# A change to a kernel

A Trainium2 kernel in Tile for eight cores. Each change is traced through the code before it is run; then its result is given, and at the end why.

## The inputs

From the reference program:

~~~python
kernel_name = 'mk_conv_seq_d1_conv_nhwc128_r2_d59a15'
~~~

The reference program's inputs, by name, type and shape, before any split over the cores:

~~~text
x: bfloat16 [32, 32, 32, 64]
L0_conv_ln1_g: bfloat16 [64]
L0_conv_ln1_b: bfloat16 [64]
L0_conv_qkv_w: bfloat16 [64, 192]
L0_conv_qkv_b: bfloat16 [192]
L0_conv_proj_w: bfloat16 [64, 64]
L0_conv_proj_b: bfloat16 [64]
L0_conv_rpb: bfloat16 [225, 4]
L0_conv_ln2_g: bfloat16 [64]
L0_conv_ln2_b: bfloat16 [64]
L0_conv_fc1_w: bfloat16 [64, 256]
L0_conv_fc1_b: bfloat16 [256]
L0_conv_fc2_w: bfloat16 [256, 64]
L0_conv_fc2_b: bfloat16 [64]
~~~

## The kernel

This version passes the check below.

~~~python
import functools
import ml_dtypes
import numpy as np
from concourse import bass, mybir
from concourse.libnrt import (
    PhysicalAddress,
    get_dma_mask_from_physical,
    logical_to_physical_core_id,
)
BF = mybir.dt.bfloat16
F32 = mybir.dt.float32
I32 = mybir.dt.int32
AF = mybir.ActivationFunctionType
ALU = mybir.AluOpType
AX = mybir.AxisListType
ENG = mybir.EngineType
ORDER = """
bn0b DVE; bn0a DVE; c0 DVE; pw0 ACT; wg POOL; W S 1 1; pv_ PE 0; pc PE 1; bv ACT; xn0 POOL; wqk ACT; pt PE 2;
bn1b DVE; pq PE 3; bn1a DVE; wv ACT; tr0 PE 0; qb ACT; c1 DVE; tab ACT; pw1 ACT; xt0 DVE; tabm POOL; W S 1 3;
q0 PE 1; xn1 DVE; m01 ACT; k0 PE 3; v0 PE 2; ke0 ACT; bn2b DVE; bn2a DVE; W S 1 1; tr1 PE 0; xt1 DVE;
W S 1 2; pb PE 3; m00 ACT; k1 PE 0; bfin ACT; qx0 X2; c2 DVE; pw2 ACT; ve0 DVE; q1 PE 1; xn2 POOL; qe1 ACT;
s01 PE 0; ke1 DVE; e01 ACT; bn3a DVE; v1 PE 3; m11 DVE; s00 PE 1; tr2 PE 2; m10 DVE; s11 PE 0; e00 ACT;
bn3b DVE; xt2 DVE; xb0 POOL; k2 PE 0; c3 DVE; pw3 ACT; ve1 DVE; pv0 PE 1 2; xn3 POOL; ke2 DVE; e11 ACT;
on0 DVE; q2 PE 3; qe2 ACT; s10 PE 1; tr3 PE 0; w1g POOL; m21 DVE; v2 PE 3; e10 ACT; xt3 DVE; m20 POOL;
ot0 PE 1; p1 PE 2; oc0 DVE; ve2 ACT; pv1 PE 0 1; w1c ACT; xb2 POOL; v3 PE 3; q3 PE 2; on1 DVE; s21 PE 0;
ve3 ACT; rs0 PE 3; qe3 ACT; xb1 POOL; ot1 PE 0; m30 DVE; e21 ACT; oc1 DVE; m31 POOL; k3 PE 1; s20 PE 1;
b20a DVE; ke3 ACT; rs1 PE 2; b20b DVE; xb3 POOL; e20 ACT; d0 DVE; s30 PE 0; b21b DVE; pv2 PE 0 1; px0 ACT;
b21a DVE; d1 DVE; xh0 DVE; e30 ACT; px1 POOL; s31 PE 1; on2 DVE; tt0 PE 3; e31 ACT; ot2 PE 0; ht0 DVE;
pv3 PE 1 3; TBL ACT; xh1 DVE; f100 PE 0; oc2 DVE; rs2 PE 2; on3 DVE; f101 PE 1; g00 ACT; b22a DVE; ot3 PE 0;
oc3 ACT; b22b DVE; tt1 PE 1; d2 DVE; rf0 PE 3; px2 POOL; fl DVE; rs3 PE 0; ht1 DVE; g01 ACT; f110 PE 0;
b23b DVE; f111 PE 1; b23a DVE; g10 ACT; flp PE 1; flc DVE; f200 PE; f201 PE; d3 DVE; xh2 DVE; g11 ACT;
rf1 PE 1; px3 POOL; tt2 PE 2; fi0 DVE; ht2 DVE; f210 PE; f211 PE; IF IF; f120 PE 0; xh3 DVE; rf2 PE 3;
g20 ACT; tt3 PE 2; fi1 DVE; ht3 DVE; f121 PE 1; g21 ACT; rf3 PE 0; f130 PE 0; f220 PE; f221 PE; g30 ACT;
fi2 DVE; f131 PE 1; f230 PE; g31 ACT; f231 PE; fi3 DVE
""".replace("\n", " ").split(";")
EPS = 1e-5
NEG = -1.0e9
def input_shard_spec():
    return {"x": (("core_a", "core_b", "hbm"), None, None, None)}
def _consts():
    ident = np.eye(128, dtype=np.float32)
    fwd = np.zeros((128, 128), np.float32)
    for cp in range(2):
        for s in range(2):
            for v in range(4):
                for r in range(8):
                    h = (8 * v + r + 4) % 32
                    fwd[(cp * 2 + s) * 32 + h, ((v * 2 + s) * 2 + cp) * 8 + r] = 1.0
    pa = np.zeros((128, 128), np.float32)
    pb = np.zeros((128, 128), np.float32)
    for u in range(2):
        for c in range(8):
            for r in range(8):
                row = u * 64 + c * 8 + r
                col = ((c % 4) * 2 + c // 4) * 2 + u
                pa[row, col * 8 + r] = 1.0
                hi = 0 if r >= 4 else 1
                pb[row, (hi * 16 + col) * 4 + r % 4] = 1.0
    dup = np.zeros((128, 128), np.float32)
    for j in range(2):
        for k in range(64):
            dup[64 * j + k, k] = dup[64 * j + k, 64 + k] = 1.0
    cen = np.zeros((128, 128), np.float32)
    for u in range(2):
        cen[64 * u:64 * u + 64, 64 * u:64 * u + 64] = np.eye(64) - 1.0 / 64
    sel = np.zeros((128, 8, 8, 8), np.float32)
    for rq in range(8):
        for c in range(8):
            for r in range(8):
                sel[(7 - c) * 15 + rq + 7 - r, rq, c, r] = 1.0
    qm = np.zeros((128, 2), np.float32)
    s = (np.arange(128) // 16) % 2
    qm[:, 0] = s == 0
    qm[:, 1] = s == 1
    mk = np.zeros((2, 8, 8, 2, 2, 8, 8), np.float32)
    i = np.arange(8) >= 4
    dif = i[:, None] != i[None, :]
    for cm in range(2):
        for rm in range(2):
            cd = dif[None, :, None, :, None] & bool(cm)
            rd = dif[None, None, :, None, :] & bool(rm)
            mk[:, :, :, cm, rm] = np.where(cd | rd, NEG, 0.0)
    return [("cen", cen), ("fwd", fwd), ("qm", qm), ("dup", dup), ("mk", mk.reshape(128, 256)),
            ("sel", sel.reshape(128, 512)), ("pa", pa), ("pb", pb), ("ident", ident)]
def kernel(tc, ins, outs):
    nc = tc.nc
    PE, DVE, ACT, POOL, SP = nc.tensor, nc.vector, nc.scalar, nc.gpsimd, nc.sync
    x = ins["x"]
    out = outs[0]
    def dram(name):
        return ins["L0_conv_" + name]
    def vec(name, pattern):
        a = dram(name)
        a = a[:, :] if len(a.shape) == 2 else a[:]
        return bass.AP(a.tensor, a.offset, pattern)
    def before(first, second):
        tc.add_manual_dep(second.ins, first.ins.name,
                          mybir.DependencyInfo(mybir.DependencyClass.NoSync, mybir.DependencyReason.DATA),
                          reason="engine order")
    with (
        tc.sbuf_pool(name="cst", bufs=1) as cst,
        tc.psum_pool(name="ps", bufs=1) as psS,
        tc.psum_pool(name="pa", bufs=1) as psA,
    ):
        parts = _consts()
        blob = np.concatenate([p for _, p in parts], axis=1).astype(ml_dtypes.bfloat16)
        cdram = nc.inline_tensor(blob, name="cdram")
        groups = [("cen", "fwd", "qm"), ("dup", "mk", "sel"), ("pa", "pb", "ident")]
        C, cdma, o = {}, [], 0
        for g in groups:
            n = sum(p.shape[1] for nm, p in parts if nm in g)
            t = cst.tile([128, n], BF, name="k_" + g[0])
            cdma.append((t, o, n))
            k = 0
            for nm, p in parts:
                if nm in g:
                    C[nm] = t[:, k:k + p.shape[1]]
                    k += p.shape[1]
            o += n
        def load_const(eng, i):
            t, o_, n_ = cdma[i]
            eng.dma_start(out=t[:], in_=cdram[:, o_:o_ + n_])
        zz = cst.tile([128, 512], BF, name="zz")
        DVE.memset(zz[:], 0.0)
        ACT.preload_act_table_set("natural_log_exp_and_others")
        xs = [cst.tile([128, 2, 4, 64], BF, name=f"xs{n}") for n in range(4)]
        xp = [cst.tile([128, 2, 4, 64], BF, name=f"xp{n}") for n in range(4)]
        qkvw = cst.tile([128, 192], BF, name="qkvw")
        colb = cst.tile([128, 4], BF, name="colb")
        rows = cst.tile([1, 512], BF, name="rows")
        T0 = cst.tile([120, 32], BF, name="T0")
        wpb = cst.tile([128, 2, 64], BF, name="wpb")
        w1 = cst.tile([128, 256], BF, name="w1")
        w2 = cst.tile([128, 2, 64], BF, name="w2")
        b2c = cst.tile([128, 64], BF, name="b2c")
        ones = cst.tile([1, 128], BF, name="ones")
        DVE.memset(ones[:], 1.0)
        eps64 = cst.tile([128, 1], F32, name="eps64")
        DVE.memset(eps64[:], 64 * EPS)
        oneb = cst.tile([128, 1], BF, name="oneb")
        DVE.memset(oneb[:], 1.0)
        mhalf = cst.tile([128, 1], F32, name="mhalf")
        DVE.memset(mhalf[:], -0.5)
        wqk = cst.tile([128, 2, 2, 2, 32], BF, name="wqk")
        DVE.memset(wqk[:], 0.0)
        wv = cst.tile([128, 2, 64], BF, name="wv")
        DVE.memset(wv[:], 0.0)
        POOL.memset(wpb[:], 0.0)
        vt = [cst.tile([128, 4, 2, 4, 17], BF, name=f"vt{n}") for n in range(4)]
        def load_xs(eng, n, cp, s):
            w0 = (8 * n + 4 + 4 * cp) % 32
            eng.dma_start(out=xs[n][64 * cp + 32 * s:64 * cp + 32 * s + 32].rearrange("p u c k -> p u (c k)"),
                          in_=x[2 * s:2 * s + 2, :, w0:w0 + 4, :].rearrange("u h w c -> h u (w c)"))
        def load_xp(eng, n, cp):
            w0 = (8 * n + 4 + 4 * cp) % 32
            eng.dma_start(out=xp[n][64 * cp:64 * cp + 64].rearrange("p s c k -> p s (c k)"),
                          in_=x[:, :, w0:w0 + 4, :].rearrange("(s u) h w c -> (u h) s (w c)", s=2))
        for cp in range(2):
            for s in range(2):
                load_xs(SP, 0, cp, s)
        POOL.dma_start(out=colb[:, 0:1], in_=vec("ln1_g", [[0, 2], [1, 64], [1, 1]]))
        POOL.dma_start(out=colb[:, 1:2], in_=vec("ln1_b", [[0, 2], [1, 64], [1, 1]]))
        POOL.dma_start(out=rows[0:1, 0:192], in_=vec("qkv_b", [[192, 1], [1, 192]]))
        POOL.dma_start(out=T0[:], in_=vec("rpb", [[4, 8], [60, 15], [1, 32]]))
        SP.dma_start(out=qkvw[:], in_=vec("qkv_w", [[0, 2], [192, 64], [1, 192]]))
        load_const(SP, 0)
        load_const(SP, 1)
        for n in (1, 2):
            for cp in range(2):
                for s in range(2):
                    load_xs(SP, n, cp, s)
        load_const(SP, 2)
        for s in range(2):
            SP.dma_start(out=wpb[64 * s:64 * s + 64, s, :], in_=dram("proj_w")[:, :])
        SP.dma_start(out=rows[0:1, 192:256], in_=vec("proj_b", [[64, 1], [1, 64]]))
        for cp in range(2):
            for s in range(2):
                load_xs(SP, 3, cp, s)
        for cp in range(2):
            load_xp(SP, 0, cp)
        SP.dma_start(out=w1[:], in_=vec("fc1_w", [[0, 2], [256, 64], [1, 256]]))
        SP.dma_start(out=colb[:, 2:3], in_=vec("ln2_g", [[0, 2], [1, 64], [1, 1]]))
        SP.dma_start(out=colb[:, 3:4], in_=vec("ln2_b", [[0, 2], [1, 64], [1, 1]]))
        SP.dma_start(out=rows[0:1, 256:512], in_=vec("fc1_b", [[256, 1], [1, 256]]))
        for n in (1, 2):
            for cp in range(2):
                load_xp(SP, n, cp)
        SP.dma_start(out=w2[:], in_=dram("fc2_w")[:, :].rearrange("(t f) c -> f t c", t=2))
        SP.dma_start(out=b2c[:], in_=vec("fc2_b", [[0, 128], [1, 64]]))
        for cp in range(2):
            load_xp(SP, 3, cp)
        for n in range(4):
            POOL.memset(vt[n][:, :, :, :, 16:17], 1.0)
        def warm(n):
            pw = psS.tile([128, 2, 512], F32, name="pw", tag="S0")
            for _ in range(n):
                PE.matmul(pw[:, 0], lhsT=zz[:, 0:128], rhs=zz[:], start=True, stop=True)
        R = {}
        def tA(slot, shape, dt, nm):
            return psA.tile(shape, dt, name=nm, tag=f"A{slot}")
        def tS(slot, shape, dt, nm):
            return psS.tile(shape, dt, name=nm, tag=f"S{slot}")
        colf = cst.tile([128, 4], F32, name="colf")
        qm = cst.tile([128, 2], F32, name="qm")
        qb = cst.tile([128, 1], F32, name="qb")
        qm4 = cst.tile([128, 2], F32, name="qm4")
        qbm = cst.tile([128, 2], F32, name="qbm")
        DIRECT = (0,)
        tab = cst.tile([128, 2, 2, 2, 64], BF, name="tab")
        wg = cst.tile([128, 192], BF, name="wg")
        bfin = cst.tile([128, 64], BF, name="bfin")
        w1g = cst.tile([128, 256], BF, name="w1g")
        w1c = cst.tile([128, 256], BF, name="w1c")
        b1c = cst.tile([128, 2], F32, name="b1c")
        bv = cst.tile([64, 1], BF, name="bv")
        rzall = cst.tile([128, 4, 2, 16], F32, name="rzall")
        def per_unit(shape, nm, dt=BF):
            return [cst.tile(shape, dt, name=f"{nm}{n}") for n in range(4)]
        XTs = per_unit([128, 16, 4, 8], "XT")
        OTs = per_unit([128, 16, 32], "OT")
        xns = per_unit([128, 4, 2, 64], "xn")
        Qts = per_unit([128, 2, 512], "Qt")
        Qfs = per_unit([128, 512], "Qf")
        Kts = per_unit([128, 512], "Kt")
        PTs = per_unit([128, 2, 2, 4, 2, 64], "PT")
        Ons = per_unit([128, 4, 2, 4, 16], "On")
        xb = per_unit([128, 2, 4, 64], "xb")
        xhs = per_unit([128, 4, 2, 64], "xh")
        HTs = per_unit([128, 4, 128], "HT")
        Gs = per_unit([128, 2, 2, 4, 128], "G")
        fins = per_unit([128, 2, 4, 64], "fin")
        sts = [per_unit([128, 4, 6], f"st{k}", F32) for k in range(2)]
        small = [[per_unit([128, 8], f"sm{k}{i}", F32) for i in range(3)] for k in range(2)]
        def s_wg(e, sl):
            POOL.tensor_copy(out=colf[:, 0:1], in_=colb[:, 0:1])
            POOL.tensor_tensor(out=wg[:], in0=qkvw[:], in1=colf[:, 0:1].broadcast_to([128, 192]), op=ALU.mult)
            POOL.tensor_copy(out=qm[:], in_=C["qm"])
            POOL.tensor_scalar(out=qm4[:], in0=qm[:], scalar1=0.25, scalar2=None, op0=ALU.mult)
        def s_pc(e, sl):
            R["pc"] = tA(sl[0], [128, 512], F32, "pc")
            PE.matmul(R["pc"][:, 0:192], lhsT=C["cen"], rhs=wg[:], start=True, stop=True)
        def s_wqk(e, sl):
            for u in range(2):
                us = slice(64 * u, 64 * u + 64)
                ACT.mul(wqk[us, :, :, u, :], R["pc"][us, 0:128].rearrange("p (k j c) -> p k j c", k=2, j=2), 8.0)
        def s_wv(e, sl):
            for u in range(2):
                us = slice(64 * u, 64 * u + 64)
                ACT.mul(wv[us, u, :], R["pc"][us, 128:192], 8.0)
        def s_pq(e, sl):
            pq = R["pq"] = tA(sl[0], [128, 512], F32, "pq")
            for j in range(2):
                for u in range(2):
                    o_ = slice(64 * j + 32 * u, 64 * j + 32 * u + 32)
                    PE.matmul(pq[o_, 0:1], lhsT=qkvw[0:64, 32 * j:32 * j + 32], rhs=colb[0:64, 1:2],
                              start=True, stop=False)
                    PE.matmul(pq[o_, 0:1], lhsT=rows[0:1, 32 * j:32 * j + 32], rhs=ones[0:1, 0:1],
                              start=False, stop=True)
        def s_qb(e, sl):
            ACT.mul(qb[:], R["pq"][:, 0:1], 0.25)
            for h2 in range(2):
                ACT.mul(qbm[:, h2:h2 + 1], R["pq"][:, 0:1], qm4[:, h2:h2 + 1])
        def s_pt(e, sl):
            pt = R["pt"] = tA(sl[0], [128, 8, 32], F32, "pt")
            for rq in range(8):
                for u in range(2):
                    PE.matmul(pt[64 * u:64 * u + 64, rq, :], lhsT=C["sel"][0:120, 64 * rq:64 * rq + 64],
                              rhs=T0[:], start=True, stop=True)
        def s_tab(e, sl):
            for j in range(2):
                ACT.copy(tab[64 * j:64 * j + 64, 0, 0].rearrange("p h (c r) -> p h c r", c=8),
                         R["pt"][64 * j:64 * j + 64].rearrange("p r (c h) -> p h c r", h=4)[:, 2 * j:2 * j + 2])
        def s_tabm(e, sl):
            for cm, rm in ((0, 1), (1, 0), (1, 1)):
                POOL.tensor_tensor(
                    out=tab[:, cm, rm], in0=tab[:, 0, 0],
                    in1=C["mk"][:, (cm * 2 + rm) * 64:(cm * 2 + rm + 1) * 64].unsqueeze(1).broadcast_to([128, 2, 64]),
                    op=ALU.add,
                )
        def s_pv_(e, sl):
            p = R["pv_"] = tA(sl[0], [128, 512], F32, "pv_")
            PE.matmul(p[0:64, 0:1], lhsT=qkvw[0:64, 128:192], rhs=colb[0:64, 1:2], start=True, stop=False)
            PE.matmul(p[0:64, 0:1], lhsT=rows[0:1, 128:192], rhs=ones[0:1, 0:1], start=False, stop=True)
        def s_bv(e, sl):
            ACT.copy(bv[:], R["pv_"][0:64, 0:1])
        def s_pb(e, sl):
            p = R["pb"] = tA(sl[0], [128, 512], F32, "pb")
            PE.matmul(p[:, 0:64], lhsT=bv[:].broadcast_to([64, 128]), rhs=wpb[0:64, 0, :], start=True, stop=False)
            PE.matmul(p[:, 0:64], lhsT=ones[:], rhs=rows[0:1, 192:256], start=False, stop=True)
        def s_bfin(e, sl):
            ACT.copy(bfin[:], R["pb"][:, 0:64])
        def s_w1g(e, sl):
            POOL.tensor_copy(out=colf[:, 2:3], in_=colb[:, 2:3])
            POOL.tensor_tensor(out=w1g[:], in0=w1[:], in1=colf[:, 2:3].broadcast_to([128, 256]), op=ALU.mult)
        def s_p1(e, sl):
            p1 = R["p1"] = tA(sl[0], [128, 512], F32, "p1")
            PE.matmul(p1[:, 0:256], lhsT=C["cen"], rhs=w1g[:], start=True, stop=True)
            for t in range(2):
                PE.matmul(p1[:, 256 + t:257 + t], lhsT=w1[0:64, 128 * t:128 * t + 128], rhs=colb[0:64, 3:4],
                          start=True, stop=False)
                PE.matmul(p1[:, 256 + t:257 + t], lhsT=rows[0:1, 256 + 128 * t:384 + 128 * t], rhs=ones[0:1, 0:1],
                          start=False, stop=True)
        def s_w1c(e, sl):
            ACT.mul(w1c[:], R["p1"][:, 0:256], 8.0)
            ACT.copy(b1c[:], R["p1"][:, 256:258])
        def m2(st):
            return st[:].rearrange("p c (g t) -> p c g t", t=3)[:, :, :, 2]
        def rstd(e, st, sm):
            vv, lg, rs = sm
            if e == "ACT":
                ACT.activation(lg[:].rearrange("p (c g) -> p c g", g=2), m2(st), AF.Ln, bias=eps64[:])
                ACT.activation(rs[:], lg[:], AF.Exp, scale=-0.5)
            else:
                POOL.tensor_tensor(out=rs[:], in0=vv[:], in1=mhalf[:].broadcast_to([128, 8]), op=ALU.pow)
        def addeps(st, sm):
            DVE.tensor_scalar(out=sm[0][:].rearrange("p (c g) -> p c g", g=2), in0=m2(st), scalar1=64 * EPS,
                              scalar2=None, op0=ALU.add)
        def sm_of(k, n):
            return [small[k][i][n] for i in range(3)]
        def copy(e, out_, in_):
            if e == "DVE":
                DVE.tensor_copy(out=out_.bitcast(I32), in_=in_.bitcast(I32))
            else:
                ACT.copy(out_, in_)
        def u_bn(n, half, e, sl):
            for c in range(2 * half, 2 * half + 2):
                DVE.bn_stats(out=sts[0][n][:, c, :], in_=xs[n][:, :, c, :].rearrange("p u k -> p k u"))
        def u_xn(n, e, sl):
            eng = POOL if e == "POOL" else DVE
            eng.tensor_tensor(out=xns[n][:].rearrange("p c u k -> p u c k"), in0=xs[n][:],
                              in1=small[0][2][n][:].rearrange("p (c u) -> p u c", u=2).unsqueeze(3)
                              .broadcast_to([128, 2, 4, 64]), op=ALU.mult)
        def u_tr(n, e, sl):
            p = R["tr", n] = tA(sl[0], [128, 4, 128], BF, "ptr")
            for c in range(4):
                PE.transpose(p[:, c, :], xns[n][:, c].rearrange("p a k -> p (a k)"), C["fwd"])
        def u_xt(n, e, sl):
            copy(e, XTs[n][:], R["tr", n][:].rearrange("q c (w r) -> q w c r", r=8))
        def qkmm(n, k, e, sl):
            p = R["qk"[k], n] = tA(sl[0], [128, 512], F32, "pqk")
            PE.matmul(p[:], lhsT=wqk[:, k].rearrange("p a b c -> p (a b c)"),
                      rhs=XTs[n][:].rearrange("q w c r -> q (w c r)"), start=True, stop=True)
        def u_qe(n, e, sl):
            if e == "ACT":
                ACT.activation(Qfs[n][:], R["q", n][:], AF.Identity, bias=qb[:], scale=0.25)
            else:
                DVE.tensor_scalar(out=Qfs[n][:], in0=R["q", n][:], scalar1=0.25, scalar2=qb[:], op0=ALU.mult,
                                  op1=ALU.add)
        def u_m(n, h2, e, sl):
            if n in DIRECT:
                if e == "ACT":
                    ACT.activation(Qts[n][:, h2, :], R["q", n][:], AF.Identity, bias=qbm[:, h2:h2 + 1],
                                   scale=qm4[:, h2:h2 + 1])
                else:
                    DVE.tensor_scalar(out=Qts[n][:, h2, :], in0=R["q", n][:], scalar1=qm4[:, h2:h2 + 1],
                                      scalar2=qbm[:, h2:h2 + 1], op0=ALU.mult, op1=ALU.add)
            elif e == "DVE":
                DVE.tensor_scalar(out=Qts[n][:, h2, :], in0=Qfs[n][:], scalar1=qm[:, h2:h2 + 1], scalar2=None,
                                  op0=ALU.mult)
            else:
                POOL.tensor_tensor(out=Qts[n][:, h2, :], in0=Qfs[n][:], in1=qm[:, h2:h2 + 1].broadcast_to([128, 512]),
                                   op=ALU.mult)
        def u_ke(n, e, sl):
            if e == "ACT":
                ACT.copy(Kts[n][:], R["k", n][:])
            else:
                DVE.tensor_copy(out=Kts[n][:], in_=R["k", n][:])
        def u_v(n, e, sl):
            p = R["v", n] = tA(sl[0], [128, 4, 2, 64], F32, "pV")
            for v in range(4):
                PE.matmul(p[:, v].rearrange("p u k -> p (u k)"),
                          lhsT=XTs[n][:, 4 * v:4 * v + 4].rearrange("q w c r -> q (w c r)"),
                          rhs=wv[:].rearrange("p u k -> p (u k)"), start=True, stop=True)
        def u_ve(n, e, sl):
            o_ = vt[n][:, :, :, :, 0:16].rearrange("p v u h d -> p (v u) h d")
            i_ = R["v", n][:].rearrange("p v u (h d) -> p (v u) h d", h=4)
            if e == "ACT":
                ACT.copy(o_, i_)
            else:
                DVE.tensor_copy(out=o_, in_=i_)
        def u_s(n, u, e, sl):
            cm = 1 if n == 3 else 0
            S = R["s", n, u] = tS(sl[0], [128, 2, 4, 128], F32, "S")
            for rm, vs in ((0, slice(0, 3)), (1, slice(3, 4))):
                for j in range(2):
                    js = slice(64 * j, 64 * j + 64)
                    nv = 3 if rm == 0 else 1
                    PE.matmul(S[:, j, vs, :], lhsT=C["dup"][js, :],
                              rhs=tab[js, cm, rm].rearrange("p h q -> p (h q)").unsqueeze(1)
                              .broadcast_to([64, nv, 128]),
                              start=(rm == 0), stop=False)
            for v in range(4):
                for s in range(2):
                    for j in range(2):
                        r0 = 64 * j + 32 * u
                        wsl = slice((2 * v + s) * 64, (2 * v + s) * 64 + 64)
                        PE.matmul(S[64 * s:64 * s + 64, j, v, :], lhsT=Kts[n][r0:r0 + 32, wsl],
                                  rhs=Qts[n][r0:r0 + 32, :, wsl], start=False, stop=(v == 3))
        def u_e(n, u, e, sl):
            ACT.activation(PTs[n][:, u].rearrange("p j v h q -> p (j v h q)"),
                           R["s", n, u][:].rearrange("p j v k -> p (j v k)"), AF.Exp)
        def u_pv(n, e, sl):
            O = R["o", n] = [tA(sl[s], [128, 4, 4, 17], F32, f"O{s}") for s in range(2)]
            for v in range(4):
                for h in range(4):
                    for u in range(2):
                        for s in range(2):
                            ss = slice(64 * s, 64 * s + 64)
                            PE.matmul(O[s][64 * u:64 * u + 64, v, h, :], lhsT=PTs[n][ss, u, h // 2, v, h % 2, :],
                                      rhs=vt[n][ss, v, u, h, :], start=True, stop=True)
        def u_on(n, e, sl):
            O = R["o", n]
            rz = [rzall[:, n, s].rearrange("p (v h) -> p v h", v=4).unsqueeze(3) for s in range(2)]
            for s in range(2):
                DVE.reciprocal(out=rz[s], in_=O[s][:, :, :, 16:17])
            for s in range(2):
                DVE.tensor_tensor(out=Ons[n][:, :, s], in0=O[s][:, :, :, 0:16],
                                  in1=rz[s].broadcast_to([128, 4, 4, 16]), op=ALU.mult)
        def u_ot(n, e, sl):
            pO = R["ot", n] = tA(sl[0], [128, 16, 32], BF, "pO")
            for v in range(4):
                src = Ons[n][:, v].rearrange("p s h d -> p (s h d)")
                if v < 3:
                    PE.transpose(pO[:, :, 8 * v + 4:8 * v + 12], src, C["pa"])
                else:
                    dst = pO[:]
                    dst = bass.AP(dst.tensor, dst.offset, [list(dst.ap[0]), [28, 2], [32, 16], [1, 4]])
                    PE.transpose(dst, src, C["pb"])
        def u_oc(n, e, sl):
            copy(e, OTs[n][:], R["ot", n][:])
        def u_xb(n, e, sl):
            POOL.tensor_tensor(out=xb[n][:].rearrange("p s c k -> p (s c) k"),
                               in0=xp[n][:].rearrange("p s c k -> p (s c) k"),
                               in1=bfin[:].unsqueeze(1).broadcast_to([128, 8, 64]), op=ALU.add)
        def resid(n, close, sl, nm):
            pp = R[nm, n] = tA(sl[0], [128, 2, 4, 64], F32, "pp")
            PE.matmul(pp[:].rearrange("p s c k -> p (s c k)"), lhsT=C["ident"],
                      rhs=xb[n][:].rearrange("p s c k -> p (s c k)"), start=True, stop=False)
            for c in range(4):
                PE.matmul(pp[:, :, c, :], lhsT=OTs[n][:, 4 * c:4 * c + 4].rearrange("q a h -> q (a h)"),
                          rhs=wpb[:].rearrange("p s k -> p (s k)"), start=False, stop=close and c == 3)
        def u_b2(n, half, e, sl):
            for c in range(2 * half, 2 * half + 2):
                DVE.bn_stats(out=sts[1][n][:, c, :], in_=R["rs", n][:, :, c, :].rearrange("p s k -> p k s"))
        def u_xh(n, e, sl):
            DVE.tensor_tensor(out=xhs[n][:].rearrange("p c s k -> p s c k"), in0=R["rs", n][:],
                              in1=small[1][2][n][:].rearrange("p (c s) -> p s c", s=2).unsqueeze(3)
                              .broadcast_to([128, 2, 4, 64]), op=ALU.mult)
        def u_tt(n, e, sl):
            p = R["tt", n] = tA(sl[0], [128, 4, 128], BF, "ptr2")
            for c in range(4):
                PE.transpose(p[:, c, :], xhs[n][:, c].rearrange("p u k -> p (u k)"), C["ident"])
        def u_ht(n, e, sl):
            copy(e, HTs[n][:], R["tt", n][:])
        def u_f1(n, t, e, sl):
            pg = R["f1", n, t] = tS(sl[0], [128, 2, 512], F32, "pg")
            for s in range(2):
                ss = slice(64 * s, 64 * s + 64)
                PE.matmul(pg[:, s], lhsT=w1c[ss, 128 * t:128 * t + 128],
                          rhs=HTs[n][ss].rearrange("p c k -> p (c k)"), start=True, stop=True)
        def u_g(n, t, e, sl):
            ACT.activation(Gs[n][:, t].rearrange("p s c k -> p (s c k)"),
                           R["f1", n, t][:].rearrange("p s k -> p (s k)"), AF.Gelu_apprx_tanh, bias=b1c[:, t:t + 1])
        def u_f2(n, t, e, sl):
            for c in range(4):
                for s in range(2):
                    PE.matmul(R["rf", n][:, s, c, :], lhsT=Gs[n][:, t, s, c, :], rhs=w2[:, t, :], start=False,
                              stop=(c == 3 and s == 1 and t == 1))
        def u_fi(n, e, sl):
            DVE.tensor_tensor(out=fins[n][:].rearrange("p s c k -> p (s c) k"),
                              in0=R["rf", n][:].rearrange("p s c k -> p (s c) k"),
                              in1=b2c[:].unsqueeze(1).broadcast_to([128, 8, 64]), op=ALU.add)
        def s_TBL(e, sl):
            ACT.preload_act_table_set("gelu_apprx_tanh_and_others")
        fl = {nm: cst.tile(sh, dt, name="fl_" + nm) for nm, sh, dt in
              (("a", [128, 128], F32), ("b", [128, 128], BF), ("c", [128, 1], BF), ("i", [1, 1], I32))}
        def s_fl(e, sl):
            f = rzall[:].rearrange("p a b c -> p (a b c)")
            DVE.tensor_scalar(out=fl["a"][:], in0=f, scalar1=1e-20, scalar2=None, op0=ALU.is_ge)
            DVE.scalar_tensor_tensor(out=fl["b"][:], in0=f, scalar=1e20, in1=fl["a"][:], op0=ALU.is_le, op1=ALU.mult,
                                     accum_out=fl["c"][:])
        def s_flp(e, sl):
            p = R["flp"] = tA(sl[0], [1, 1], F32, "pf")
            PE.matmul(p[:], lhsT=oneb[:], rhs=fl["c"][:], start=True, stop=True)
        def s_flc(e, sl):
            DVE.tensor_copy(out=fl["i"][:], in_=R["flp"][:])
        def s_W(e, sl):
            pw = tA(sl[0], [128, 512], F32, "pw") if e == "A" else tS(sl[0], [128, 2, 512], F32, "pw")[:, 0]
            for _ in range(sl[1]):
                PE.matmul(pw[:, :] if e == "A" else pw, lhsT=zz[:, 0:128], rhs=zz[:], start=True, stop=True)
        def s_IF(e, sl):
            pass
        F = {}
        for nm in ("wg", "pc", "wqk", "wv", "pq", "qb", "pt", "tab", "tabm", "pv_", "bv", "pb", "bfin", "w1g", "p1",
                   "w1c", "TBL", "W", "fl", "flp", "flc", "IF"):
            F[nm] = locals()["s_" + nm]
        part = functools.partial
        for n in DIRECT:
            F[f"qx{n}"] = lambda e, sl: None
        for n in range(4):
            for nm in ("xn", "tr", "xt", "qe", "ke", "v", "ve", "pv", "on", "ot", "oc", "xb", "xh", "tt", "ht", "fi"):
                F[f"{nm}{n}"] = part(locals()["u_" + nm], n)
            for nm in ("m", "s", "e", "f1", "g", "f2"):
                for k in range(2):
                    F[f"{nm}{n}{k}"] = part(locals()["u_" + nm], n, k)
            for k in range(2):
                F[f"bn{n}{'ab'[k]}"] = part(u_bn, n, k)
                F[f"b2{n}{'ab'[k]}"] = part(u_b2, n, k)
            F[f"q{n}"] = part(qkmm, n, 0)
            F[f"k{n}"] = part(qkmm, n, 1)
            F[f"c{n}"] = part(lambda n_, e, sl: addeps(sts[0][n_], sm_of(0, n_)), n)
            F[f"d{n}"] = part(lambda n_, e, sl: addeps(sts[1][n_], sm_of(1, n_)), n)
            F[f"pw{n}"] = part(lambda n_, e, sl: rstd(e, sts[0][n_], sm_of(0, n_)), n)
            F[f"px{n}"] = part(lambda n_, e, sl: rstd(e, sts[1][n_], sm_of(1, n_)), n)
            F[f"rs{n}"] = part(lambda n_, e, sl: resid(n_, True, sl, "rs"), n)
            F[f"rf{n}"] = part(lambda n_, e, sl: resid(n_, False, sl, "rf"), n)
        with tc.manual_schedule(engines={ENG.PE, ENG.DVE, ENG.Activation, ENG.Pool}):
            warm(9)
            for step in ORDER:
                nm, e, *sl = step.split()
                F[nm](e, [int(k) for k in sl])
        rbufs = [cst.tile([128, 8, 512], BF, name=f"rbuf{i}") for i in range(4)]
        def store(src, b0, i):
            n = src.shape[1]
            for cp in range(2):
                w0 = (8 * i + 4 * cp + 4) % 32
                dst = out[:, :, w0:w0 + 4, :].rearrange("(r s u) h w c -> (u h) (r s) (w c)", u=2, s=2)
                SP.dma_start(out=dst[:, 2 * b0:2 * b0 + 2 * n],
                             in_=src[64 * cp:64 * cp + 64].rearrange("p r s c k -> p (r s) (c k)"))
        NP = 4
        with tc.collective(replica_groups=[list(range(8))], shared_outs=[r[:] for r in rbufs], sems=NP) as cc:
            for arm in tc.SwitchCoreId([ENG.Pool, ENG.SP], n=128):
                me = int(arm) % 128
                lg = arm.logical
                rank = lg % 8
                root = logical_to_physical_core_id(lg - rank, arm.node_id_4)
                if rank == 0:
                    cc.wait_entry_barrier(synchronizes=[r[:] for r in rbufs])
                    tot = 0
                    for r in range(1, 8):
                        src = logical_to_physical_core_id(lg - rank + r, arm.node_id_4)
                        tot += bin(get_dma_mask_from_physical(src, root)).count("1")
                    for i in (0, 1, 2, 3):
                        store(fins[i][:].unsqueeze(1), 0, i)
                        cc.wait_inc(cc.sems[i], tot, acquire=[rbufs[i][:]])
                        store(rbufs[i][:, 1:8, :].rearrange("p r (s c k) -> p r s c k", s=2, c=4), 1, i)
                else:
                    pa = PhysicalAddress.from_phys(root, node_id=arm.node_id_4)
                    for i in (0, 1, 2, 3):
                        cc.remote_dma(rbufs[i][:, rank, :], fins[i][:].rearrange("p s c k -> p (s c k)"),
                                      remote_sem=cc.sems[i], pid=pa.pnc, routing_id=pa.rid,
                                      dma_engine_mask=get_dma_mask_from_physical(me, root))
~~~

## The check

Each version is built for the chip and then run in the instruction-level simulator with its race detector on. The run must end, and the outputs must be finite and agree with the reference within bounds. A version can fail by a data race, a semaphore race, a deadlock, NaN or inf, wrong values, a read of memory that it has not written, or a refusal by the build. The simulator fills memory that was never written with NaN and refuses most reads of bytes that still belong to an earlier tile. Tile gives a tile its slot at its first write; tiles of one tag take their slots in the order in which the code first writes them, while other ready work may be reordered; a deadlock over slots is found when the kernel is built.

## Change 1, to the kernel above

~~~diff
--- before.py
+++ after.py
@@ -15,23 +15,23 @@
 AX = mybir.AxisListType
 ENG = mybir.EngineType
 ORDER = """
-bn0b DVE; bn0a DVE; c0 DVE; pw0 ACT; wg POOL; W S 1 1; pv_ PE 0; pc PE 1; bv ACT; xn0 POOL; wqk ACT; pt PE 2;
-bn1b DVE; pq PE 3; bn1a DVE; wv ACT; tr0 PE 0; qb ACT; c1 DVE; tab ACT; pw1 ACT; xt0 DVE; tabm POOL; W S 1 3;
-q0 PE 1; xn1 DVE; m01 ACT; k0 PE 3; v0 PE 2; ke0 ACT; bn2b DVE; bn2a DVE; W S 1 1; tr1 PE 0; xt1 DVE;
-W S 1 2; pb PE 3; m00 ACT; k1 PE 0; bfin ACT; qx0 X2; c2 DVE; pw2 ACT; ve0 DVE; q1 PE 1; xn2 POOL; qe1 ACT;
-s01 PE 0; ke1 DVE; e01 ACT; bn3a DVE; v1 PE 3; m11 DVE; s00 PE 1; tr2 PE 2; m10 DVE; s11 PE 0; e00 ACT;
-bn3b DVE; xt2 DVE; xb0 POOL; k2 PE 0; c3 DVE; pw3 ACT; ve1 DVE; pv0 PE 1 2; xn3 POOL; ke2 DVE; e11 ACT;
-on0 DVE; q2 PE 3; qe2 ACT; s10 PE 1; tr3 PE 0; w1g POOL; m21 DVE; v2 PE 3; e10 ACT; xt3 DVE; m20 POOL;
-ot0 PE 1; p1 PE 2; oc0 DVE; ve2 ACT; pv1 PE 0 1; w1c ACT; xb2 POOL; v3 PE 3; q3 PE 2; on1 DVE; s21 PE 0;
-ve3 ACT; rs0 PE 3; qe3 ACT; xb1 POOL; ot1 PE 0; m30 DVE; e21 ACT; oc1 DVE; m31 POOL; k3 PE 1; s20 PE 1;
-b20a DVE; ke3 ACT; rs1 PE 2; b20b DVE; xb3 POOL; e20 ACT; d0 DVE; s30 PE 0; b21b DVE; pv2 PE 0 1; px0 ACT;
-b21a DVE; d1 DVE; xh0 DVE; e30 ACT; px1 POOL; s31 PE 1; on2 DVE; tt0 PE 3; e31 ACT; ot2 PE 0; ht0 DVE;
-pv3 PE 1 3; TBL ACT; xh1 DVE; f100 PE 0; oc2 DVE; rs2 PE 2; on3 DVE; f101 PE 1; g00 ACT; b22a DVE; ot3 PE 0;
-oc3 ACT; b22b DVE; tt1 PE 1; d2 DVE; rf0 PE 3; px2 POOL; fl DVE; rs3 PE 0; ht1 DVE; g01 ACT; f110 PE 0;
-b23b DVE; f111 PE 1; b23a DVE; g10 ACT; flp PE 1; flc DVE; f200 PE; f201 PE; d3 DVE; xh2 DVE; g11 ACT;
-rf1 PE 1; px3 POOL; tt2 PE 2; fi0 DVE; ht2 DVE; f210 PE; f211 PE; IF IF; f120 PE 0; xh3 DVE; rf2 PE 3;
-g20 ACT; tt3 PE 2; fi1 DVE; ht3 DVE; f121 PE 1; g21 ACT; rf3 PE 0; f130 PE 0; f220 PE; f221 PE; g30 ACT;
-fi2 DVE; f131 PE 1; f230 PE; g31 ACT; f231 PE; fi3 DVE
+bn0b DVE; bn0a DVE; c0 DVE; pw0 ACT; wg POOL; W S 1 1; pq PE 0; xn0 DVE; pc PE 1; qb ACT; bn1b DVE; pt PE 2;
+wqk ACT; pv_ PE 3; bv ACT; tr0 PE 0; bn1a DVE; wv ACT; c1 DVE; xt0 DVE; tab ACT; pw1 ACT; bn2a DVE;
+tabm POOL; W S 1 3; v0 PE 3; xn1 DVE; k0 PE 1; ke0 ACT; q0 PE 2; bn2b DVE; m01 ACT; W S 1 2; tr1 PE 0;
+c2 DVE; pb PE 1; xt1 DVE; pw2 ACT; bfin ACT; W S 1 1; v1 PE 0; m00 ACT; ve0 DVE; xn2 DVE; k1 PE 1; ve1 ACT;
+qx0 X2; q1 PE 3; ke1 DVE; s00 PE 0; qe1 ACT; bn3a DVE; tr2 PE 2; s01 PE 1; m11 POOL; e00 ACT; xt2 DVE;
+v2 PE 0; m10 DVE; e01 ACT; q2 PE 1; xb0 POOL; bn3b DVE; c3 DVE; qe2 DVE; s11 PE 0; pw3 ACT; e11 ACT; m21 DVE;
+w1g POOL; k2 PE 3; ke2 DVE; s10 PE 1; p1 PE 2; e10 ACT; m20 DVE; xb1 POOL; s21 PE 0; xn3 DVE; ve2 DVE;
+tr3 PE 1; w1c ACT; e21 ACT; pv1 PE 3 2; xb2 POOL; xt3 DVE; k3 PE 0; q3 PE 1; on1 DVE; ke3 ACT; s20 PE 1;
+qe3 ACT; v3 PE 0; e20 ACT; xb3 POOL; m30 DVE; ot1 PE 2; oc1 DVE; pv0 PE 3 1; ve3 ACT; rs1 PE 2; m31 DVE;
+on0 DVE; s31 PE 0; pv2 PE 0 1; b21b DVE; e31 ACT; b21a DVE; ot0 PE 3; d1 DVE; s30 PE 1; px1 ACT; on2 DVE;
+oc0 ACT; ot2 PE 0; xh1 DVE; e30 ACT; rs0 PE 1; tt1 PE 3; oc2 ACT; b20a DVE; ht1 ACT; pv3 PE 2 0; b20b DVE;
+rs2 PE 3; d0 DVE; TBL ACT; on3 DVE; px0 POOL; f111 PE 0; b22b DVE; f110 PE 1; ot3 PE 0; g11 ACT; b22a DVE;
+rf1 PE 2; oc3 DVE; d2 DVE; g10 ACT; xh0 DVE; px2 POOL; rs3 PE 0; tt0 PE 1; fl DVE; b23a DVE; f210 PE;
+f211 PE; b23b DVE; ht0 ACT; flp PE 1; f100 PE 0; d3 DVE; px3 POOL; fi1 DVE; f101 PE 1; xh2 DVE; g00 ACT;
+rf0 PE 2; tt2 PE 3; flc DVE; IF IF; ht2 ACT; xh3 DVE; f200 PE; g01 ACT; rf3 PE 1; f120 PE 0; tt3 PE 3;
+f201 PE; g20 ACT; ht3 DVE; fi0 DVE; f121 PE 1; f130 PE 0; g21 ACT; rf2 PE 0; g30 ACT; f131 PE 1; f220 PE;
+f221 PE; f230 PE; g31 ACT; fi2 DVE; f231 PE; fi3 DVE
 """.replace("\n", " ").split(";")
 EPS = 1e-5
 NEG = -1.0e9
@@ -200,6 +200,28 @@
             return psA.tile(shape, dt, name=nm, tag=f"A{slot}")
         def tS(slot, shape, dt, nm):
             return psS.tile(shape, dt, name=nm, tag=f"S{slot}")
+        names = [step.split() for step in ORDER]
+        pos = {w[0]: i for i, w in enumerate(names) if w[0] != "W"}
+        reader = {"rs": "xh", "tt": "ht", "ot": "oc", "rf": "fi"}
+        live, busy = set(), {"A": set(), "S": set()}
+        for w in names[:pos["IF"]]:
+            key, last = w[0], None
+            if key[:2] in reader and key[2:].isdigit():
+                last = reader[key[:2]] + key[2]
+            elif key[:2] == "f1":
+                last = "g" + key[2:]
+            if last and pos[last] > pos["IF"]:
+                live.add(key)
+                busy["S" if key[:2] == "f1" else "A"].add(int(w[2]))
+        freeA = min(set(range(4)) - busy["A"])
+        freeS = min(set(range(2)) - busy["S"])
+        replaying = [False]
+        def own(key, kind, sl, shape, dt, nm):
+            if replaying[0] and key in live:
+                return R[key]
+            sl = (freeS if kind == "S" else freeA) if replaying[0] else sl[0]
+            R[key] = (tS if kind == "S" else tA)(sl, shape, dt, nm)
+            return R[key]
         colf = cst.tile([128, 4], F32, name="colf")
         qm = cst.tile([128, 2], F32, name="qm")
         qb = cst.tile([128, 1], F32, name="qb")
@@ -400,7 +422,11 @@
             ACT.activation(PTs[n][:, u].rearrange("p j v h q -> p (j v h q)"),
                            R["s", n, u][:].rearrange("p j v k -> p (j v k)"), AF.Exp)
         def u_pv(n, e, sl):
-            O = R["o", n] = [tA(sl[s], [128, 4, 4, 17], F32, f"O{s}") for s in range(2)]
+            if replaying[0]:
+                t = tS(freeS, [128, 2, 512], F32, "Oslow")
+                O = R["o", n] = [t[:, s, 0:272].rearrange("p (v h d) -> p v h d", v=4, h=4) for s in range(2)]
+            else:
+                O = R["o", n] = [tA(sl[s], [128, 4, 4, 17], F32, f"O{s}")[:] for s in range(2)]
             for v in range(4):
                 for h in range(4):
                     for u in range(2):
@@ -417,7 +443,7 @@
                 DVE.tensor_tensor(out=Ons[n][:, :, s], in0=O[s][:, :, :, 0:16],
                                   in1=rz[s].broadcast_to([128, 4, 4, 16]), op=ALU.mult)
         def u_ot(n, e, sl):
-            pO = R["ot", n] = tA(sl[0], [128, 16, 32], BF, "pO")
+            pO = own(f"ot{n}", "A", sl, [128, 16, 32], BF, "pO")
             for v in range(4):
                 src = Ons[n][:, v].rearrange("p s h d -> p (s h d)")
                 if v < 3:
@@ -427,13 +453,13 @@
                     dst = bass.AP(dst.tensor, dst.offset, [list(dst.ap[0]), [28, 2], [32, 16], [1, 4]])
                     PE.transpose(dst, src, C["pb"])
         def u_oc(n, e, sl):
-            copy(e, OTs[n][:], R["ot", n][:])
+            copy(e, OTs[n][:], R[f"ot{n}"][:])
         def u_xb(n, e, sl):
             POOL.tensor_tensor(out=xb[n][:].rearrange("p s c k -> p (s c) k"),
                                in0=xp[n][:].rearrange("p s c k -> p (s c) k"),
                                in1=bfin[:].unsqueeze(1).broadcast_to([128, 8, 64]), op=ALU.add)
         def resid(n, close, sl, nm):
-            pp = R[nm, n] = tA(sl[0], [128, 2, 4, 64], F32, "pp")
+            pp = own(f"{nm}{n}", "A", sl, [128, 2, 4, 64], F32, "pp")
             PE.matmul(pp[:].rearrange("p s c k -> p (s c k)"), lhsT=C["ident"],
                       rhs=xb[n][:].rearrange("p s c k -> p (s c k)"), start=True, stop=False)
             for c in range(4):
@@ -441,34 +467,34 @@
                           rhs=wpb[:].rearrange("p s k -> p (s k)"), start=False, stop=close and c == 3)
         def u_b2(n, half, e, sl):
             for c in range(2 * half, 2 * half + 2):
-                DVE.bn_stats(out=sts[1][n][:, c, :], in_=R["rs", n][:, :, c, :].rearrange("p s k -> p k s"))
+                DVE.bn_stats(out=sts[1][n][:, c, :], in_=R[f"rs{n}"][:, :, c, :].rearrange("p s k -> p k s"))
         def u_xh(n, e, sl):
-            DVE.tensor_tensor(out=xhs[n][:].rearrange("p c s k -> p s c k"), in0=R["rs", n][:],
+            DVE.tensor_tensor(out=xhs[n][:].rearrange("p c s k -> p s c k"), in0=R[f"rs{n}"][:],
                               in1=small[1][2][n][:].rearrange("p (c s) -> p s c", s=2).unsqueeze(3)
                               .broadcast_to([128, 2, 4, 64]), op=ALU.mult)
         def u_tt(n, e, sl):
-            p = R["tt", n] = tA(sl[0], [128, 4, 128], BF, "ptr2")
+            p = own(f"tt{n}", "A", sl, [128, 4, 128], BF, "ptr2")
             for c in range(4):
                 PE.transpose(p[:, c, :], xhs[n][:, c].rearrange("p u k -> p (u k)"), C["ident"])
         def u_ht(n, e, sl):
-            copy(e, HTs[n][:], R["tt", n][:])
+            copy(e, HTs[n][:], R[f"tt{n}"][:])
         def u_f1(n, t, e, sl):
-            pg = R["f1", n, t] = tS(sl[0], [128, 2, 512], F32, "pg")
+            pg = own(f"f1{n}{t}", "S", sl, [128, 2, 512], F32, "pg")
             for s in range(2):
                 ss = slice(64 * s, 64 * s + 64)
                 PE.matmul(pg[:, s], lhsT=w1c[ss, 128 * t:128 * t + 128],
                           rhs=HTs[n][ss].rearrange("p c k -> p (c k)"), start=True, stop=True)
         def u_g(n, t, e, sl):
             ACT.activation(Gs[n][:, t].rearrange("p s c k -> p (s c k)"),
-                           R["f1", n, t][:].rearrange("p s k -> p (s k)"), AF.Gelu_apprx_tanh, bias=b1c[:, t:t + 1])
+                           R[f"f1{n}{t}"][:].rearrange("p s k -> p (s k)"), AF.Gelu_apprx_tanh, bias=b1c[:, t:t + 1])
         def u_f2(n, t, e, sl):
             for c in range(4):
                 for s in range(2):
-                    PE.matmul(R["rf", n][:, s, c, :], lhsT=Gs[n][:, t, s, c, :], rhs=w2[:, t, :], start=False,
+                    PE.matmul(R[f"rf{n}"][:, s, c, :], lhsT=Gs[n][:, t, s, c, :], rhs=w2[:, t, :], start=False,
                               stop=(c == 3 and s == 1 and t == 1))
         def u_fi(n, e, sl):
             DVE.tensor_tensor(out=fins[n][:].rearrange("p s c k -> p (s c) k"),
-                              in0=R["rf", n][:].rearrange("p s c k -> p (s c) k"),
+                              in0=R[f"rf{n}"][:].rearrange("p s c k -> p (s c) k"),
                               in1=b2c[:].unsqueeze(1).broadcast_to([128, 8, 64]), op=ALU.add)
         def s_TBL(e, sl):
             ACT.preload_act_table_set("gelu_apprx_tanh_and_others")
@@ -484,12 +510,72 @@
             PE.matmul(p[:], lhsT=oneb[:], rhs=fl["c"][:], start=True, stop=True)
         def s_flc(e, sl):
             DVE.tensor_copy(out=fl["i"][:], in_=R["flp"][:])
+        def slow_table():
+            tabT = cst.tile([128, 2, 2, 2, 128], BF, name="tabT")
+            p = tA(freeA, [128, 8, 128], BF, "pT")
+            for i in range(8):
+                for j in range(2):
+                    PE.transpose(p[64 * j:64 * j + 64, i, :], tab[:, i // 4, i // 2 % 2, i % 2, :], C["ident"])
+            DVE.tensor_copy(out=tabT[:].rearrange("p a b c k -> p (a b c) k"), in_=p[:])
+            return tabT
+        slow = {nm: cst.tile(sh, dt, name="slow_" + nm) for nm, sh, dt in
+                (("m", [128, 8], F32), ("d", [128, 8, 64], F32), ("P", [128, 8, 64], BF))}
+        def slow_softmax(n, u, j, tabT):
+            cm = 1 if n == 3 else 0
+            r0 = 64 * j + 32 * u
+            js = slice(64 * j, 64 * j + 64)
+            S = tA(freeA, [128, 4, 2, 64], F32, "Sq")
+            for rm, vs in ((0, slice(0, 3)), (1, slice(3, 4))):
+                nv = 3 if rm == 0 else 1
+                PE.matmul(S[:, vs], lhsT=C["dup"][js, :],
+                          rhs=tabT[js, cm, rm, :, js].unsqueeze(1).broadcast_to([64, nv, 2, 64]),
+                          start=(rm == 0), stop=False)
+            for v in range(4):
+                for s in range(2):
+                    wsl = slice((2 * v + s) * 64, (2 * v + s) * 64 + 64)
+                    for h2 in range(2):
+                        PE.matmul(S[64 * s:64 * s + 64, v, h2, :], lhsT=Qts[n][r0:r0 + 32, h2, wsl],
+                                  rhs=Kts[n][r0:r0 + 32, wsl], start=False, stop=(v == 3 and h2 == 1))
+            Sv = S[:].rearrange("p v h k -> p (v h) k")
+            DVE.tensor_reduce(out=slow["m"][:], in_=Sv, op=ALU.max, axis=AX.X)
+            DVE.tensor_tensor(out=slow["d"][:], in0=Sv, in1=slow["m"][:].unsqueeze(2).broadcast_to([128, 8, 64]),
+                              op=ALU.subtract)
+            ACT.activation(slow["P"][:], slow["d"][:], AF.Exp)
+            p = tA(freeA, [128, 8, 128], BF, "pT")
+            for i in range(8):
+                for s in range(2):
+                    PE.transpose(p[64 * s:64 * s + 64, i, :], slow["P"][:, i, :], C["ident"])
+            for s in range(2):
+                ss = slice(64 * s, 64 * s + 64)
+                DVE.tensor_copy(out=PTs[n][ss, u, j].rearrange("p v h q -> p (v h) q"), in_=p[ss, :, ss])
         def s_W(e, sl):
             pw = tA(sl[0], [128, 512], F32, "pw") if e == "A" else tS(sl[0], [128, 2, 512], F32, "pw")[:, 0]
             for _ in range(sl[1]):
                 PE.matmul(pw[:, :] if e == "A" else pw, lhsT=zz[:, 0:128], rhs=zz[:], start=True, stop=True)
         def s_IF(e, sl):
-            pass
+            rv = nc.values_load(fl["i"][0:1, 0:1], engines={ENG.PE, ENG.DVE, ENG.Activation, ENG.Pool},
+                                min_val=0, max_val=16384)
+            with tc.If(rv < 16384, preferred_fallthrough_block=False):
+                replaying[0] = True
+                saved = dict(R)
+                tabT = slow_table()
+                for n in range(4):
+                    for u in range(2):
+                        for j in range(2):
+                            slow_softmax(n, u, j, tabT)
+                    u_pv(n, "PE", None)
+                    u_on(n, "DVE", None)
+                    for nm in ("ot", "oc", "rs", "b2a", "b2b", "d", "px", "xh", "tt", "ht", "f10", "g0", "f11", "g1", "rf",
+                               "f20", "f21", "fi"):
+                        cut = 2 if nm[:2] in ("b2", "f1", "f2") else 1 if nm[0] in "dg" else 2
+                        nm = f"{nm[:cut]}{n}{nm[cut:]}"
+                        if pos[nm] < pos["IF"]:
+                            F[nm](names[pos[nm]][1], None)
+                if pos["TBL"] < pos["IF"]:
+                    ACT.preload_act_table_set("gelu_apprx_tanh_and_others")
+                replaying[0] = False
+                R.clear()
+                R.update(saved)
         F = {}
         for nm in ("wg", "pc", "wqk", "wv", "pq", "qb", "pt", "tab", "tabm", "pv_", "bv", "pb", "bfin", "w1g", "p1",
                    "w1c", "TBL", "W", "fl", "flp", "flc", "IF"):
@@ -516,8 +602,7 @@
             F[f"rf{n}"] = part(lambda n_, e, sl: resid(n_, False, sl, "rf"), n)
         with tc.manual_schedule(engines={ENG.PE, ENG.DVE, ENG.Activation, ENG.Pool}):
             warm(9)
-            for step in ORDER:
-                nm, e, *sl = step.split()
+            for nm, e, *sl in names:
                 F[nm](e, [int(k) for k in sl])
         rbufs = [cst.tile([128, 8, 512], BF, name=f"rbuf{i}") for i in range(4)]
         def store(src, b0, i):
@@ -540,13 +625,13 @@
                     for r in range(1, 8):
                         src = logical_to_physical_core_id(lg - rank + r, arm.node_id_4)
                         tot += bin(get_dma_mask_from_physical(src, root)).count("1")
-                    for i in (0, 1, 2, 3):
+                    for i in (1, 0, 2, 3):
                         store(fins[i][:].unsqueeze(1), 0, i)
                         cc.wait_inc(cc.sems[i], tot, acquire=[rbufs[i][:]])
                         store(rbufs[i][:, 1:8, :].rearrange("p r (s c k) -> p r s c k", s=2, c=4), 1, i)
                 else:
                     pa = PhysicalAddress.from_phys(root, node_id=arm.node_id_4)
-                    for i in (0, 1, 2, 3):
+                    for i in (1, 0, 2, 3):
                         cc.remote_dma(rbufs[i][:, rank, :], fins[i][:].rearrange("p s c k -> p (s c k)"),
                                       remote_sem=cc.sems[i], pid=pa.pnc, routing_id=pa.rid,
                                       dma_engine_mask=get_dma_mask_from_physical(me, root))
~~~

### Trace

1. Hunks in order.
- ORDER is rewritten: A0..A3 and S0/S1 slots move, several steps change engine, `IF` now follows `flc`.
- `names`, `pos`, `live`, `busy`, `freeA`, `freeS` and `own` are new; they pick PSUM tags.
- `u_pv` gains a replay form on an S slot, and passes APs instead of tiles.
- `ot`, `rs`, `rf`, `tt`, `f1` go through `own`; the R keys become strings such as `"rs0"`.
- New `slow_table`, `slow_softmax`, SBUF tiles `tabT` and `slow_*`, PSUM tiles `pT`, `Sq`, `Oslow`.
- `s_IF` now loads `fl["i"]` into registers and opens a `tc.If`.
- The step loop reads `names`; store and remote order becomes (1, 0, 2, 3).

2. ORDER, start, slots by hand. `pq` A0, `pc` A1, `pt` A2, `pv_` A3. Does any second tenant precede a reader of the first? `qb` reads pq before `tr0` takes A0. `bv` precedes `v0` on A3. `wqk` and `wv` precede `k0` on A1. `tab` precedes `q0` on A2. Then `xt0` precedes `tr1` (A0), `ke0` precedes `pb` (A1), `xt1` precedes `v1` (A0), `bfin` precedes `k1` (A1), `ve0` precedes `q1` (A3), and both `m01` and `m00` precede `tr2` (A2). Data: `qb` needs qm4 from `wg`, which is earlier; `v0` needs `wv` and `xt0`, both earlier.

3. Middle. `v2` A0 after `ve1`; `q2` A1 after `ke1`; `k2` A3 after `qe1`; `p1` A2 after `xt2`; `tr3` A1 after `qe2`; `pv1` A3/A2 after `ke2` and `w1c`; `k3` A0 after `ve2`; `q3` A1 after `xt3`; `v3` A0 after `ke3`; `ot1` A2 after `on1`; `pv0` A3/A1 after `on1` and `qe3`; `rs1` A2 after `oc1`; `pv2` A0/A1 after `ve3` and `on0`. S slots: s00 S0, s01 S1, s11 S0 after `e00`, s10 S1 after `e01`, s21 S0 after `e11`, s20 S1 after `e10`, s31 S0 after `e21`, s30 S1 after `e20`. Both masks of each unit come first: m11 and m10 before s11, m21 and m20 before s21, m30 and m31 before s31.

4. End. `ot0` A3 after `on0`; `ot2` A0 after `on2`; `rs0` A1 after `on2`; `tt1` A3 after `oc0`; `pv3` A2/A0 after `xh1` and `oc2`; `rs2` A3 after `ht1`; `ot3` A0 and `rf1` A2 after `on3`; `rs3` A0 after `oc3`; `tt0` A1 after `xh0`; `flp` A1 after `ht0`; `rf0` A2 after `fi1`; `tt2` A3 after `xh2`. After IF: `rf3` A1 after `flc`, `tt3` A3 after `ht2`, `rf2` A0 after `xh3`. f111/f110 follow e31/e30; f100 follows g11, f101 follows g10, f120 follows g00, f121 follows g01, f130 follows g20, f131 follows g21. `f210` comes after `g10`, `f230` after `g30` and `rf3`. Every wait points to an earlier step of one sequence, so this list holds no cycle.

5. Is the reciprocal buffer complete when the flag is computed? `fl` reads all of rzall; on1, on0, on2, on3 all precede it. 4·2·16 = 128 columns, every one written. `flp` and `flc` precede IF. The healthy count is 128·128 = 16384, so `rv < 16384` is false on ordinary data; row sums up to 128 are exact in bf16.

6. Which tiles are alive over IF? The loop tests each last reader's position. `rs3` (xh3 after) gives A0; `tt2` (ht2 after) gives A3; `rf0` (fi0 after) gives A2; `f101` (g01 after) gives S1. `rf1` is closed by `fi1`, `f100` by `g00`. Hence freeA = 1 and freeS = 0, and neither `min` meets an empty set. Was A1 missed because `flp` is not in `reader`? `flc` stands immediately before IF, so A1 has no later reader. S0 likewise: `g00` precedes.

7. Replay body. A one-buffer tag would lock if two A1 tiles were needed at once.
- `slow_table` writes pT and copies it to tabT.
- Each `slow_softmax` uses Sq, is read by the reduce and the subtract, then pT takes A1 after Sq's last reader.
- Unit 0: ot0, rs0, tt0 take A1 in turn, f100 takes S0, f101 and rf0 return live tiles; f200 lies after IF and is skipped.
- Unit 1: rs1, then tt1, f110 and f111 on S0 in turn with g10 between them, rf1 on A1, f210, f211, fi1.
- Unit 2 ends with tt2 in its live A3. Unit 3 ends with rs3 in its live A0, then b2, d3, px3.

`Oslow` on S0 is read by `u_on` before f100. No two demands overlap. Names: "b2a" cut 2 gives `b20a`; "g0" cut 1 gives `g00`; "f21" gives `f211` for n=1; "px" gives `px1`. All exist in F and pos. `sl` is None, but `own` never indexes it while replaying.

8. Are the replay operands legal? `pT` [128,8,128] bf16 is 2048 bytes, `Sq` 4·2·64·4 = 2048 bytes: one bank each. `Oslow` has two banks; 0:272 = 4·4·17. Transposes take [128,64] to [64,128] bf16 with even unit-step rows, the form in which the Trainium skill's PSUM page says each element lands at its own address. `tabT[js, cm, rm, :, js]` is [64,2,64]; with the broadcast it matches `S[:, vs]`, at most 384 columns. Its first matmul starts the bank; the rm=1 matmul finds clear bits and overwrites, then the QK products add. The subtract has one PSUM input, within the VectorE limit. No Pool operand is in PSUM. The contents agree too: `PTs[n][ss, u, j]` receives p[64s+k, (v h), 64s+q], the layout `u_pv` reads.

9. Bank conflicts. Could different row tiles write one bank together, the case the Trainium skill's PSUM page warns of? In Sq one r0 is used per tile, following the 64-row dup product in the same row half. In `u_pv`, half s goes to O[s]: separate A banks, and separate banks of Oslow since `t[:, s]` is 2 KiB apart.

10. Does If leave stale handles? `saved = dict(R)` is restored, so ht2, fi0, xh3 and g01 use the outer tiles. Whether or not the block runs, the four live tiles hold valid data: written before IF, and rewritten whole inside. Activation tables: Exp runs inside after TBL, and the block ends with the gelu preload, so g01 meets its set. How the builder places loads within the block is not printed.

11. New engine choices. `m11 POOL`, `px0 POOL` and `px2 POOL` read SBUF only. `oc0`, `oc2`, `ht0` on ACT read PSUM into SBUF. `px1 ACT` uses Ln/Exp before TBL. DVE copies of K and V write SBUF. The SBUF growth is about 5 KiB.

12. Collective order: the root stores and waits 1, 0, 2, 3; the senders send in that order, each with `cc.sems[i]` and `rbufs[i]` of the same index. The threshold `tot` is unchanged and no semaphore is shared between indices. fi1 is in fact first finished, so no wait inverts.

13. Weighing: the sequence, slots, live set and names all close. The riskiest new access is the branch reusing A1 and S0 while four tiles stay live; `freeA = min(set(range(4)) - busy["A"])` with the reader positions closes it. The residual risk is how the builder treats `values_load` and `If` inside the manual schedule, which the lines do not show. The forecast is a pass.

Verdict before the run: it passes the check (chance of passing: 80 in 100).

### Result

The version passed the check.

## Why change 1 passed

A near version deadlocked:

~~~text
concourse.bass_interp.DeadlockException: Deadlock detected!
Tile ptr2_2092 (needed by I-2093, InstMatmult from kernel.py::478) is waiting for a slot of tag 'A1' of pool 'pa' (bufs=1); all of that tag's slots are held by pp_2086.
If the tiles on a line above must be live at the same time, raise bufs= for their tag or give some of them another tag.
Core 0, ins I-2094, InstMatmult from kernel.py::478 deadlocked waiting for instruction I-2093, InstMatmult from kernel.py::478 to start in instruction I-2094
Core 0, ins I-2095, InstMatmult from kernel.py::478 deadlocked waiting for instruction I-2093, InstMatmult from kernel.py::478 to start in instruction I-2095
[cut]
~~~

From that version to this one:

~~~diff
--- before.py
+++ after.py
@@ -566,7 +566,10 @@
                     u_pv(n, "PE", None)
                     u_on(n, "DVE", None)
-                for nm, e_, *sl_ in names[:pos["IF"]]:
-                    if nm[:2] in ("ot", "oc", "rs", "b2", "px", "xh", "tt", "ht", "f1", "rf", "f2", "fi") or                             (nm[0] in "dg" and nm[1:].isdigit()):
-                        F[nm](e_, None)
+                    for nm in ("ot", "oc", "rs", "b2a", "b2b", "d", "px", "xh", "tt", "ht", "f10", "g0", "f11", "g1", "rf",
+                               "f20", "f21", "fi"):
+                        cut = 2 if nm[:2] in ("b2", "f1", "f2") else 1 if nm[0] in "dg" else 2
+                        nm = f"{nm[:cut]}{n}{nm[cut:]}"
+                        if pos[nm] < pos["IF"]:
+                            F[nm](names[pos[nm]][1], None)
                 if pos["TBL"] < pos["IF"]:
                     ACT.preload_act_table_set("gelu_apprx_tanh_and_others")
~~~

The riskiest spot is the replay branch. With `rs3`, `tt2`, `rf0` and `f101` live, `busy` leaves only A1 and S0, so every other replayed PSUM tile shares a tag of the pools opened with `bufs=1`.

The near version replayed `for nm, e_, *sl_ in names[:pos["IF"]]`, the fast order, where slots A0 to A3 are spread out. There `rs0 PE 1; tt1 PE 3` stand next to each other; in the branch both take A1. `rs0`'s tile is free only after `xh0`. On DVE, `xh0` follows `b22b`, which reads `rs2`, and `rs2` stands behind the blocked `tt1` on PE: a cycle. The message names `ptr2_2092` waiting on A1 held by `pp_2086`, five ids lying between 2086 and 2092, as many as the matmuls of `resid`. That the pair is `rs0` and `tt1` is likely; the message gives no unit.

The passing version indents the loop into `for n in range(4)` and lists "rs", "b2a", "b2b", "d", "px", "xh", "tt". Each A1 or S0 tile's last reader is written before the next tile of that tag, and no reader depends on a later tenant. The rule that one slot must be released before its next tile comes from the message; the order comes from the code.

On healthy data `rv < 16384` is false, so the branch's values are likely not run.

On a chip. No chip run of this version is shown, and a pass in the simulator leaves that open.

The trace in hindsight. Step 7 decided it: it asked whether two A1 tiles are needed at once and walked unit 0 through `ot`, `rs`, `tt`. Step 6 supplied `freeA` = 1 and `freeS` = 0, which recount correctly.

Step 11 is false in two entries: under "New engine choices" it lists "`px0` POOL and `px2` POOL"; the earlier ORDER already had `px2 POOL`, and of those two only `px0` moved, from ACT. The DVE copies of K are not new either: every `ke` step keeps its earlier engine, and of the V copies only `ve2` moved to DVE.

Step 13's doubt about `values_load` and `If` inside the manual schedule, and step 10's about table loads, rested on the unprinted builder. The pass settles that the build accepts them; the branch's numerical result is likely not run.

To carry over. When a fallback branch replays scheduled steps with fewer one-buffer PSUM tags, check in the replay order that each tile's last reader does not depend, through any engine's queue, on a later tile of the same tag.
